# A change to a kernel

A Trainium2 kernel in raw Bass for eight cores. Each change is traced through the code before it is run; then its result is given, and at the end why.

## The inputs

From the reference program:

~~~python
kernel_name = 'mk_seq_preln_d1_jaxref_2048_846929'
def setup_inputs(seed: int = 0):
    np.random.seed(seed)
    _w = jnp.asarray
    def _L0_attn_setup():
        import jax, jax.numpy as jnp
        import numpy as np
        B, T, D, S = (4, 4096, 2048, 2048)
        EPS = 1e-05
        def _rmsnorm(x, w, eps):
            var = jnp.mean(jnp.square(x), axis=-1, keepdims=True)
            return x * jax.lax.rsqrt(var + eps) * w
        def _linear_scan(f, z):
            def step(h, fz):
                f_t, z_t = fz
                h = f_t * h + z_t
                return (h, h)
            h0 = jnp.zeros((f.shape[0], f.shape[2]), dtype=f.dtype)
            fT = jnp.swapaxes(f, 0, 1)
            zT = jnp.swapaxes(z, 0, 1)
            _, hs = jax.lax.scan(step, h0, (fT, zT))
            return jnp.swapaxes(hs, 0, 1)
        key = jax.random.key(seed)
        ks = jax.random.split(key, 10)
        sd = 1.0 / np.sqrt(D)
        ss = 1.0 / np.sqrt(S)
        return {'x': jax.random.normal(ks[0], (B, T, D), dtype=jnp.float32), 'rms_w': jnp.ones((D,), dtype=jnp.float32), 'Wf_w': jax.random.uniform(ks[1], (S, D), minval=-sd, maxval=sd, dtype=jnp.float32), 'Wf_b': jax.random.uniform(ks[2], (S,), minval=-sd, maxval=sd, dtype=jnp.float32), 'Wzg_w': jax.random.uniform(ks[3], (S, D), minval=-sd, maxval=sd, dtype=jnp.float32), 'Wz_w': jax.random.uniform(ks[4], (S, D), minval=-sd, maxval=sd, dtype=jnp.float32), 'Wga_w': jax.random.uniform(ks[5], (S, D), minval=-sd, maxval=sd, dtype=jnp.float32), 'Wgb_w': jax.random.uniform(ks[6], (S, D), minval=-sd, maxval=sd, dtype=jnp.float32), 'Wout_w': jax.random.uniform(ks[7], (D, S), minval=-ss, maxval=ss, dtype=jnp.float32), 'Wout_b': jax.random.uniform(ks[8], (D,), minval=-ss, maxval=ss, dtype=jnp.float32)}
    _L0_attn_in = _L0_attn_setup()
    def _L0_ffn_setup():
        import jax, jax.numpy as jnp
        import numpy as np
        TOPK = 2
        key = jax.random.key(seed)
        ks = jax.random.split(key, 6)
        B, T, H, S, r, ad = (2, 4096, 2048, 32, 16, 32)
        h = jax.random.normal(ks[0], (B, T, H), dtype=jnp.float32)
        Wr = jax.random.normal(ks[1], (S, H), dtype=jnp.float32) * 0.02
        U = jax.random.normal(ks[2], (S, H, r), dtype=jnp.float32) * 0.02
        V = jax.random.normal(ks[3], (S, r, H), dtype=jnp.float32) * 0.02
        attr = jax.random.normal(ks[4], (S, ad), dtype=jnp.float32) * 0.02
        Wa = jax.random.normal(ks[5], (1, ad), dtype=jnp.float32) * 0.02
        return {'h': h, 'Wr': Wr, 'U': U, 'V': V, 'attr': attr, 'Wa': Wa}
    _L0_ffn_in = _L0_ffn_setup()
    _d = {
        "L0_attn_x": _L0_attn_in["x"],
        "L0_attn_rms_w": _L0_attn_in["rms_w"],
        "L0_attn_Wf_w": _L0_attn_in["Wf_w"],
        "L0_attn_Wf_b": _L0_attn_in["Wf_b"],
        "L0_attn_Wzg_w": _L0_attn_in["Wzg_w"],
        "L0_attn_Wz_w": _L0_attn_in["Wz_w"],
        "L0_attn_Wga_w": _L0_attn_in["Wga_w"],
        "L0_attn_Wgb_w": _L0_attn_in["Wgb_w"],
        "L0_attn_Wout_w": _L0_attn_in["Wout_w"],
        "L0_attn_Wout_b": _L0_attn_in["Wout_b"],
        "L0_ffn_Wr": _L0_ffn_in["Wr"],
        "L0_ffn_U": _L0_ffn_in["U"],
        "L0_ffn_V": _L0_ffn_in["V"],
        "L0_ffn_attr": _L0_ffn_in["attr"],
        "L0_ffn_Wa": _L0_ffn_in["Wa"],
    }
    _x0 = _d["L0_attn_x"]
    _d["L0_attn_x"] = jax.random.normal(jax.random.fold_in(jax.random.key(seed), 1), (8, 2048, 2048), dtype=_x0.dtype)
    del _x0
    return _d
~~~

## The kernel

This version passes the check below. Parts that the changes do not touch are left out, as marked.

~~~python
import numpy as np
from contextlib import ExitStack
import concourse.bass as bass
import concourse.mybir as mybir
from concourse.bass_utils import run_bass_kernel_spmd
F32 = mybir.dt.float32
BF16 = mybir.dt.bfloat16
AF = mybir.ActivationFunctionType
ALU = mybir.AluOpType
AX = mybir.AxisListType
EPS = 1e-5
D = T = S = 2048
NE, R, AD = 32, 16, 32
KD = 16
NC = 16
NJ = 8
H = 512
GA, GB, ZG, Z, F = range(5)
A11, S3, A12, A22, S1, S2, S4 = range(7)
B11, T4, B21, B22, T1, T2, T3 = range(7)
BANK_A, BANK_D, BANK_B, BANK_C = range(4)
PRODUCTS = (("P1", A11, B11, BANK_A), ("P6", S2, T2, BANK_D), ("P7", S3, T3, BANK_B),
            ("P5", S1, T1, BANK_C), ("P2", A12, B21, BANK_A), ("P4", A22, T4, BANK_B),
            ("P3", S4, B22, BANK_C))
BANK_OF = {"11": BANK_A, "22": BANK_D, "21": BANK_B, "12": BANK_C}
STEPS = [(p, b, sc) for p, b in ((GA, 0), (GB, 0), (GA, 1), (GB, 1), (ZG, 0), (ZG, 1), (Z, 0), (Z, 1), (F, 0), (F, 1))
         for sc in range(2)]
NS = len(STEPS)
GROUPS = [(0, p, 1) for p in range(5)]
GROUPS += [(j, p, i) for j in range(1, NJ)
           for p, i in ((GA, 0), (GA, 1), (GB, 0), (GB, 1), (ZG, 0), (ZG, 1), (Z, 0), (F, 0), (Z, 1), (F, 1))]
NG = len(GROUPS)
WHEN = {key: g for g, key in enumerate(GROUPS)}
SET_OF = [5 + g if j == 0 else 5 * j + 5 + p for g, (j, p, i) in enumerate(GROUPS)]
NSET = SET_OF[-1] + 1
FIRST = {m: SET_OF.index(m) for m in range(5, NSET)}
LAST = {m: NG - 1 - SET_OF[::-1].index(m) for m in range(5, NSET)}
SUMS_IN = {FIRST[m] - (1 if m <= 10 or m % 5 == F else 2): m for m in range(6, NSET)}
def v_bank(c, n):
    return n if c >= NC - 3 else (4, 5, 6, 4)[n]
def step_bank(h):
    return 2 * ((h // 2) % 2) + h % 2
def base_of(g):
    return 4 * ((g + 1) % 2)
def quarter(step):
    return str(step[1] + 1) + str(step[2] + 1)
BY_DMA = 8
TR_BEHIND = {1: (4,), 3: (5, 6, 7), 5: (8,), 6: (9,), 7: (10,), 8: (11,), 10: (12,), 11: (13,), 13: (14,), 14: (15,)}
STATS_IN = {4: 9, 5: 10, 6: 11, 7: 12, 8: 13, 9: 14, 10: 15}
def tr_bank(c):
    return (4, 6, 0, 2)[c] if c < 4 else 4 + 2 * (c % 2)
QUARTERS = (B11, B21, T4, B22)
WEIGHTS_BEHIND = (3, 4, 7)
class Signal:
    def __init__(self, sem, known, step=1):
        self.sem, self.known, self.step = sem, known, step
        self.n = 0
        self.table = {}
    def mark(self, *key):
        self.n += self.step
        self.table[key] = self.n
        return self.step
    def at(self, *key):
        return self.known[key] if self.known else self.step
def build_program():
    return emit_program(emit_program({})[1])[0]
def emit_program(tables):
    nc = bass.Bass("TRN2", target_bir_lowering=False)
    x_h = nc.dram_tensor("x", [T, D], F32, kind="ExternalInput")
    wp_h = nc.dram_tensor("wp", [5 * NJ * 128, 4096], F32, kind="ExternalInput")
    wo_h = nc.dram_tensor("wo", [4 * 128, KD * 512], F32, kind="ExternalInput")
    u_h = nc.dram_tensor("u", [128, KD * 512], F32, kind="ExternalInput")
    v_h = nc.dram_tensor("v", [128, 4 * D], F32, kind="ExternalInput")
    wr_h = nc.dram_tensor("wr", [128, KD * NE], F32, kind="ExternalInput")
    rmsfb_h = nc.dram_tensor("rmsfb", [128, 2 * KD], F32, kind="ExternalInput")
    woutb_h = nc.dram_tensor("woutb", [1, D], F32, kind="ExternalInput")
    attwa_h = nc.dram_tensor("attwa", [AD, NE + 128], F32, kind="ExternalInput")
    id_h = nc.dram_tensor("idm", [128, 128], F32, kind="ExternalInput")
    out_h = nc.dram_tensor("out", [T, D], F32, kind="ExternalOutput")
    wob_h = nc.dram_tensor("wob", [4 * 128, KD * 512], BF16, kind="Internal")
    ub_h = nc.dram_tensor("ub", [128, KD * 512], BF16, kind="Internal")
    vb_h = nc.dram_tensor("vb", [128, 4 * D], BF16, kind="Internal")
    gs_h = nc.dram_tensor("gs", [8 * 128, 14 * 256], BF16, kind="Internal")
    es = ExitStack()
    E = es.enter_context
    aop = E(nc.sbuf_tensor("aop", [128, 2 * 7 * 8 * H], BF16))
    wset = E(nc.sbuf_tensor("wset", [128, 3 * 7 * 1024], BF16))
    cu = E(nc.sbuf_tensor("cu", [128, 6 * H], F32))
    sg = E(nc.sbuf_tensor("sg", [128, 2 * 2 * 1024], BF16))
    og = E(nc.sbuf_tensor("og", [128, 2 * 2 * 1024], BF16))
    zb = E(nc.sbuf_tensor("zb", [128, 2 * 2 * 1024], BF16))
    fh = E(nc.sbuf_tensor("fh", [128, 4 * 1024], BF16))
    idbf = E(nc.sbuf_tensor("idbf", [128, 128], BF16))
    rmsfb = E(nc.sbuf_tensor("rmsfb_s", [128, 2 * KD], F32))
    wr_sb = E(nc.sbuf_tensor("wr_sb", [128, KD * NE], BF16))
    attwa = E(nc.sbuf_tensor("attwa_s", [AD, NE + 128], F32))
    bout3 = E(nc.sbuf_tensor("bout3", [128, 512], F32))
    awb = E(nc.sbuf_tensor("awb", [128, NE], F32))
    s0 = E(nc.sbuf_tensor("s0", [128, 2], BF16))
    stats = E(nc.sbuf_tensor("stats", [128, 2 * 24], F32))
    lnp = E(nc.sbuf_tensor("lnp", [128, NC * 12], F32))
    l2 = E(nc.sbuf_tensor("l2", [128, 2 * 8], F32))
    rt = E(nc.sbuf_tensor("rt", [128, 2 * 16], F32))
    top8 = E(nc.sbuf_tensor("top8", [128, 2 * 8], F32))
    zap = E(nc.sbuf_tensor("zap", [128, 2 * NE], F32))
    msk = E(nc.sbuf_tensor("msk", [128, 2 * NE], F32))
    pexp = E(nc.sbuf_tensor("pexp", [128, 2 * NE], F32))
    g0 = E(nc.sbuf_tensor("g0", [128, 2 * NE], F32))
    junk = E(nc.sbuf_tensor("junk", [128, 2 * NE], F32))
    ps = [E(nc.psum_tensor(f"ps{i}", [128, 512], F32)) for i in range(8)]
    rmsw, wfb = rmsfb[:, 0:KD], rmsfb[:, KD:2 * KD]
    def a_op(i, op):
        return aop[:, (i * 7 + op) * 8 * H:(i * 7 + op + 1) * 8 * H]
    def w_op(m, op):
        return wset[:, ((m % 3) * 7 + op) * 1024:((m % 3) * 7 + op + 1) * 1024]
    def c_u(g, k):
        return cu[:, ((g % 2) * 3 + k) * H:((g % 2) * 3 + k + 1) * H]
    def block_of(buf, i, q):
        off = (i * 2 + int(q[1]) - 1) * 1024 + (int(q[0]) - 1) * H
        return buf[:, off:off + H]
    def state_of(buf, i, b):
        return buf[:, (i * 2 + b) * 1024:(i * 2 + b + 1) * 1024]
    def fb_of(q):
        off = (int(q[1]) - 1) * 1024 + (int(q[0]) - 1) * H
        return fh[:, off:off + H]
    xin0 = [a_op(i, op).bitcast(F32) for i in range(2) for op in (S1, S2, S4)]
    xn0 = [sg[:, 2048:4096], og[:, 2048:4096], zb[:, 2048:4096]]
    wstage = [a_op(1, op).bitcast(F32) for op in (A11, A12, S3, A22)] + [cu[:, 0:2048], fh[:].bitcast(F32)]
    aop0 = aop[:, 0:7 * 8 * H]
    aop1 = aop[:, 7 * 8 * H:14 * 8 * H]
# ... lines 131 to 146 left out
    def signal(name, step=1):
        signals[name] = Signal(E(nc.semaphore(name)), tables.get(name, {}), step)
        return signals[name]
    xt_ld = [signal(f"xt_ld{b}", 16) for b in range(3)]
    rms_ld = signal("rms_ld", 16)
# ... lines 152 to 154 left out
    x_ld = [signal(f"x_ld{b}", 16) for b in range(6)]
    st_ld = [signal(f"st_ld{b}", 16) for b in range(6)]
    w_ld = [signal(f"w_ld{s}", 16) for s in range(3)]
    cast_st = signal("cast_st", 16)
# ... lines 159 to 167 left out
    pe_aw = signal("pe_aw")
    pe_tr = signal("pe_tr")
    pe_prod = signal("pe_prod")
    pe_wout = signal("pe_wout")
# ... lines 172 to 178 left out
    act_ev = signal("act_ev")
# ... lines 180 to 183 left out
    act_route = signal("act_route")
    dve_init = signal("dve_init")
    dve_ln = signal("dve_ln")
    dve_ev = signal("dve_ev")
    dve_ssum = signal("dve_ssum")
    dve_tsum = signal("dve_tsum")
    dve_u = signal("dve_u")
    dve_gate = signal("dve_gate")
    dve_x1 = signal("dve_x1")
    dve_ln2 = signal("dve_ln2")
    dve_route = signal("dve_route")
    dve_out = signal("dve_out")
    def pool_program(e):
        def load_w(m):
            if m in (3, 4, 5, 6, 7):
                e.wait_ge(pe_prod.sem, pe_prod.at("step", m - 3, 1, 1))
            elif m >= 8:
                e.wait_ge(pe_prod.sem, pe_prod.at(LAST[m - 3], "P3"))
            n = m if m < 5 else m - 5
            e.dma_start(out=wset[:, (m % 3) * 7168:(m % 3) * 7168 + 4096],
                        in_=wp_h[n * 128:(n + 1) * 128, :]).then_inc(w_ld[m % 3].sem, w_ld[m % 3].mark(m))
        def xn_of(c):
            w = lnp[:, c * 12:(c + 1) * 12]
            e.wait_ge(x_ld[c % 6].sem, x_ld[c % 6].at(c))
            e.wait_ge(act_ln.sem, act_ln.at("shift", c))
            if c >= BY_DMA + 3:
                e.wait_ge(xt_ld[c % 3].sem, xt_ld[c % 3].at(c - 3, 1))
            elif c >= 3:
                e.wait_ge(pe_tr.sem, pe_tr.at(c - 3))
            e.tensor_scalar(xn0[c % 3], xin0[c % 6], w[:, 7:8], w[:, 10:11], ALU.mult, ALU.add
                            ).then_inc(pool_xn.sem, pool_xn.mark(c))
        def cast_w(m, q):
            half = QUARTERS[q] // 2
            e.wait_ge(st_ld[2 * m + half].sem, st_ld[2 * m + half].at(m, half))
            e.tensor_copy(w_op(m, QUARTERS[q]), wstage[2 * m + half][:, (QUARTERS[q] % 2) * 1024:(QUARTERS[q] % 2 + 1) * 1024]
                          ).then_inc(pool_w.sem, pool_w.mark(m, q))
        e.dma_start(out=idbf[:], in_=id_h[:, :]).then_inc(idbf_ld.sem, idbf_ld.mark("all"))
        for c in range(NC):
            xn_of(c)
            if c in WEIGHTS_BEHIND:
                for q in range(4):
                    cast_w(WEIGHTS_BEHIND.index(c), q)
            if c in (11, 13):
                load_w(c // 2 - 2)
        for m in range(5, NSET):
            load_w(m)
            if m == 8:
                e.dma_start(out=wr_sb[:], in_=wr_h[:, :]).then_inc(wr_ld.sem, wr_ld.mark("all"))
            if 12 <= m < 28 and m % 4 == 0:
                q = (m - 12) // 4
                e.dma_start(out=wob_h[q * 128:(q + 1) * 128, :], in_=wo_h[q * 128:(q + 1) * 128, :]
                            ).then_inc(cast_st.sem, cast_st.mark("wo", q))
            if m == 28:
                e.dma_start(out=ub_h[:, :], in_=u_h[:, :]).then_inc(cast_st.sem, cast_st.mark("u"))
            if m == 32:
                e.dma_start(out=vb_h[:, :], in_=v_h[:, :]).then_inc(cast_st.sem, cast_st.mark("all"))
    def sync_program(e):
        def load_x(c):
            if c >= 6:
                e.wait_ge(pool_xn.sem, pool_xn.at(c - 6))
            e.dma_start(out=xin0[c % 6], in_=x_h[c * 128:(c + 1) * 128, :]
                        ).then_inc(x_ld[c % 6].sem, x_ld[c % 6].mark(c))
        def transpose_by_dma(c):
            e.wait_ge(pool_xn.sem, pool_xn.at(c))
            i, half, t0 = c // 8, (c // 4) % 2, (c % 4) * 128
            for kh in range(2):
                dst = a_op(i, (A11, A12, S3, A22)[2 * half + kh]).rearrange("p (k t) -> p k t", k=8)
                e.dma_start_transpose(out=dst[:, :, t0:t0 + 128], in_=xn0[c % 3][:, kh * 1024:(kh + 1) * 1024]
                                      ).then_inc(xt_ld[c % 3].sem, xt_ld[c % 3].mark(c, kh))
        for c in range(NC):
            load_x(c)
            if c >= 14:
                transpose_by_dma(c - 6)
            if c in WEIGHTS_BEHIND:
                m = WEIGHTS_BEHIND.index(c)
                for half in range(2):
                    e.dma_start(out=wstage[2 * m + half], in_=wp_h[m * 128:(m + 1) * 128, half * 2048:(half + 1) * 2048]
                                ).then_inc(st_ld[2 * m + half].sem, st_ld[2 * m + half].mark(m, half))
        for c in range(10, NC):
            transpose_by_dma(c)
        gs_v = gs_h.ap().rearrange("(q p) (k t) -> p q k t", p=128, t=256)
        for j in range(NJ - 1):
            for i in range(2):
                for b in range(2):
                    e.wait_ge(dve_gate.sem, dve_gate.at(j, i, "gated", b))
                    e.dma_start(out=gs_v[:, 4 * i:4 * i + 4, 2 * j + b, :],
                                in_=state_of(og, i, b).rearrange("p (q t) -> p q t", q=4)
                                ).then_inc(g_st[2 * i + b].sem, g_st[2 * i + b].mark(j))
        for b in range(2):
            e.wait_ge(g_st[b].sem, g_st[b].at(NJ - 2))
        e.wait_ge(pe_prod.sem, pe_prod.at(LAST[NSET - 3], "P3"))
        load_g(e, 0)
        e.dma_start(out=wset[:, 3584:6656].bitcast(F32), in_=woutb_h[:, 0:1536].to_broadcast([128, 1536])
                    ).then_inc(b_ld.sem, b_ld.mark("012"))
        e.dma_start(out=bout[3], in_=woutb_h[:, 1536:2048].to_broadcast([128, 512])
                    ).then_inc(b_ld.sem, b_ld.mark("all"))
        e.wait_ge(pe_prod.sem, pe_prod.at(LAST[NSET - 2], "P3"))
        load_x2(e, 0)
        e.wait_ge(pe_prod.sem, pe_prod.at(NG - 1, "P3"))
        e.dma_start(out=wo_sb[3], in_=wob_h[384:512, :]).then_inc(wo_ld[3].sem, wo_ld[3].mark("all"))
        e.dma_start(out=u_sb, in_=ub_h[:, :]).then_inc(uv_ld[0].sem, uv_ld[0].mark("all"))
        e.wait_ge(dve_gate.sem, dve_gate.at(NJ - 1, 1, "gated", 1))
        load_x2(e, 1)
        load_g(e, 1)
        def h2t_dma(c):
            e.wait_ge(act_ln2.sem, act_ln2.at("h2", c))
            e.wait_ge(dve_ln2.sem, dve_ln2.at("h2", c))
            if c >= 2:
                e.wait_ge(pe_route.sem, pe_route.at(c - 2, "hu"))
            e.dma_start_transpose(out=h2t[c % 2].rearrange("p (k t) -> p k t", k=KD), in_=h2[c % 2]
                                  ).then_inc(h2t_ld[c % 2].sem, h2t_ld[c % 2].mark(c))
        def gut_dma(c):
            e.wait_ge(dve_route.sem, dve_route.at(c, "gu"))
            if c >= 2:
                e.wait_ge(pe_v.sem, pe_v.at(c - 2, 3))
            e.dma_start_transpose(out=gut[c % 2].rearrange("p (k t) -> p k t", k=4), in_=gu[c % 2]
                                  ).then_inc(gut_ld[c % 2].sem, gut_ld[c % 2].mark(c))
# ... lines 301 to 313 left out
                    for b in range(2, 4):
                        e.wait_ge(g_st[b].sem, g_st[b].at(NJ - 2))
                load_g(e, c // 2 + 2)
            if c >= 2:
                store_out(e, c - 2)
        store_out(e, NC - 2)
        for n in range(4):
            e.wait_ge(dve_out.sem, dve_out.at(NC - 1, n))
            e.dma_start(out=out_h[(NC - 1) * 128:NC * 128, n * 512:(n + 1) * 512],
                        in_=x1[(NC - 1) % 4][:, n * 512:(n + 1) * 512]
                        ).then_inc(out_st[(NC - 1) % 4].sem, out_st[(NC - 1) % 4].mark(NC - 1))
        for c in range(NC - 4, NC):
            e.wait_ge(out_st[c % 4].sem, out_st[c % 4].at(c))
    def load_x2(e, c):
        e.dma_start(out=xin2[c % 2], in_=x_h[c * 128:(c + 1) * 128, :]
                    ).then_inc(x2_ld[c % 2].sem, x2_ld[c % 2].mark(c))
    def load_g(e, q):
        e.dma_start(out=gin[q % 2], in_=gs_h[q * 128:(q + 1) * 128, :]
                    ).then_inc(g_ld[q % 2].sem, g_ld[q % 2].mark(q))
    def store_out(e, c):
        e.wait_ge(dve_out.sem, dve_out.at(c, 3))
        e.dma_start(out=out_h[c * 128:(c + 1) * 128, :], in_=x1[c % 4]
                    ).then_inc(out_st[c % 4].sem, out_st[c % 4].mark(c))
    def wait_evac(e, c):
        e.wait_ge(dve_ev.sem, dve_ev.at(c))
        if c < BY_DMA:
            e.wait_ge(act_ev.sem, act_ev.at(c, KD - 1))
    def tensor_program(e):
        def transpose_x(c):
            e.wait_ge(pool_xn.sem, pool_xn.at(c))
            if c >= 4:
                wait_evac(e, c - 2 if c >= 6 else c - 4)
            for k in range(KD):
                ins = e.transpose(psb[tr_bank(c) + k // 8][:, (k % 8) * 128:(k % 8 + 1) * 128],
                                  xn0[c % 3][:, k * 128:(k + 1) * 128], idbf[:])
            ins.then_inc(pe_tr.sem, pe_tr.mark(c))
        def step(h):
            p, b, sc = STEPS[h]
            if b == 0 and p < 3:
                e.wait_ge(pool_w.sem, pool_w.at(p, 2 * sc + 1))
            elif b == 0 and sc == 0:
                e.wait_ge(w_ld[p % 3].sem, w_ld[p % 3].at(p))
            if h >= 4:
                free(0, STEPS[h - 4][0], 0, quarter(STEPS[h - 4]))
            out = ps[step_bank(h)][:]
            for k in range(KD):
                if h in (0, 4) and k % 8 == 0:
                    for c in range(h, h + 4):
                        if k == 0:
                            e.wait_ge(dve_ev.sem, dve_ev.at(c))
                        else:
                            e.wait_ge(act_ev.sem, act_ev.at(c, KD - 1))
                ins = e.matmul(out, w_op(p, ((B11, T4), (B21, B22))[k // 8][sc])[:, (k % 8) * 128:(k % 8 + 1) * 128],
                               a_op(0, ((A11, A12), (S3, A22))[b][k // 8])[:, (k % 8) * H:(k % 8 + 1) * H],
                               start=(k == 0), stop=(k == KD - 1))
            ins.then_inc(pe_prod.sem, pe_prod.mark("step", p, b, sc))
        def product(g, name, op, wop, bank):
            j, p, i = GROUPS[g]
            m = SET_OF[g]
            out = ps[base_of(g) + bank][:]
            for kk in range(8):
                ins = e.matmul(out, w_op(m, wop)[:, kk * 128:(kk + 1) * 128],
                               a_op(i, op)[:, kk * H:(kk + 1) * H],
                               start=(kk == 0 and name in ("P1", "P6", "P7", "P5")), stop=(kk == 7),
                               skip_group_check=True)
            ins.then_inc(pe_prod.sem, pe_prod.mark(g, name))
        def free(j, p, i, q):
            if p in (GA, ZG, F):
                e.wait_ge(act_gate.sem, act_gate.at(j, p, i, q))
            else:
                e.wait_ge(dve_gate.sem, dve_gate.at(j, p, i, q))
        def bank_free(g, q):
            if g == 1:
                h = NS - 4 + BANK_OF[q]
                free(0, STEPS[h][0], 0, quarter(STEPS[h]))
            elif g >= 2:
                free(*GROUPS[g - 2], q)
        e.wait_ge(idbf_ld.sem, idbf_ld.at("all"))
        for c in range(4):
            transpose_x(c)
        for h in range(NS):
            step(h)
            if h == 17:
                e.wait_ge(att_ld.sem, att_ld.at("all"))
                wait_evac(e, NC - 1)
                e.matmul(ps[7][:, 0:NE], attwa[:, NE:NE + 128], attwa[:, 0:NE], start=True, stop=True
                         ).then_inc(pe_aw.sem, pe_aw.mark("all"))
            for c in TR_BEHIND.get(h, ()):
                if c < BY_DMA:
                    transpose_x(c)
        for g in range(NG):
            j, p, i = GROUPS[g]
            m = SET_OF[g]
            for name, op, wop, bank in PRODUCTS:
                if name == "P1":
                    e.wait_ge(w_ld[m % 3].sem, w_ld[m % 3].at(m))
                    if g == 0:
                        wait_evac(e, NC - 2)
                        wait_evac(e, NC - 1)
                    bank_free(g, "11")
                elif name == "P6":
                    e.wait_ge(dve_tsum.sem, dve_tsum.at(m, "T2"))
                    if g in (0, 5):
                        e.wait_ge(dve_ssum.sem, dve_ssum.at(i, "S2"))
                    bank_free(g, "22")
                elif name == "P7":
                    e.wait_ge(dve_tsum.sem, dve_tsum.at(m, "T3"))
                    if g in (0, 5):
                        e.wait_ge(dve_ssum.sem, dve_ssum.at(i, "S3"))
                    bank_free(g, "21")
                elif name == "P5":
                    if g == 0:
                        e.wait_ge(act_aw.sem, act_aw.at("all"))
                    bank_free(g, "12")
                elif name == "P2":
                    e.wait_ge(act_c1.sem, act_c1.at(g))
                elif name == "P4":
                    e.wait_ge(dve_tsum.sem, dve_tsum.at(m, "T4"))
                    e.wait_ge(dve_u.sem, dve_u.at(g, "u3"))
                elif name == "P3":
                    if g in (0, 5):
                        e.wait_ge(dve_ssum.sem, dve_ssum.at(i, "S4"))
# ... lines 436 to 438 left out
        def transpose_gu(c):
            e.wait_ge(dve_route.sem, dve_route.at(c, "gu"))
            for k in range(4):
                ins = e.transpose(gut_ps[:, k * 128:(k + 1) * 128], gu[c % 2][:, k * 128:(k + 1) * 128], idbf[:])
            ins.then_inc(pe_route.sem, pe_route.mark(c, "gut"))
        def v_of(c, ns):
            if c < NC - 3:
                e.wait_ge(gut_ld[c % 2].sem, gut_ld[c % 2].at(c))
            else:
                e.wait_ge(act_route.sem, act_route.at(c, "gut"))
            for n in ns:
                if c == NC - 3:
                    e.wait_ge(dve_x1.sem, dve_x1.at(NC - 1, n))
                elif c > NC - 3:
                    e.wait_ge(dve_out.sem, dve_out.at(c - 1, n))
                elif n == 3:
                    e.wait_ge(dve_out.sem, dve_out.at(c, 0))
                for k in range(4):
# ... lines 457 to 460 left out
        def transpose_h2(c):
            e.wait_ge(act_ln2.sem, act_ln2.at("h2", c))
            e.wait_ge(dve_ln2.sem, dve_ln2.at("h2", c))
            e.wait_ge(dve_out.sem, dve_out.at(NC - 4, 3))
            for k in range(KD):
                ins = e.transpose(psb[4 + k // 8][:, (k % 8) * 128:(k % 8 + 1) * 128],
                                  h2[c % 2][:, k * 128:(k + 1) * 128], idbf[:])
            ins.then_inc(pe_h2t.sem, pe_h2t.mark(c))
        def scores_and_u(c):
            if c < NC - 2:
                e.wait_ge(h2t_ld[c % 2].sem, h2t_ld[c % 2].at(c))
            else:
                if c == NC - 2:
                    e.wait_ge(act_route.sem, act_route.at(NC - 3, "gut"))
# ... lines 475 to 518 left out
    def wout(e, c, n):
# ... lines 520 to 525 left out
        for k in range(KD):
            if k == KD - 2 and n == 0 and c in (0, 8):
                e.wait_ge(dve_gate.sem, dve_gate.at(NJ - 1, c // 8, "gated", 1))
            if k < KD - 2:
                tokens = gt[:, k * 256 + (c % 2) * 128:k * 256 + (c % 2 + 1) * 128]
            else:
                tokens = state_of(og, c // 8, k - KD + 2)[:, (c % 8) * 128:(c % 8 + 1) * 128]
            ins = e.matmul(ps[n][:], tokens,
# ... lines 534 to 536 left out
    def scalar_program(e):
        def scale_of(c):
            w = lnp[:, c * 12:(c + 1) * 12]
            e.wait_ge(dve_ln.sem, dve_ln.at("stat", c))
            e.activation(w[:, 4:6], w[:, 2:4], AF.Ln).then_inc(act_ln.sem, act_ln.mark("ln", c))
            e.wait_ge(act_ln.sem, act_ln.at("ln", c))
            e.activation(w[:, 6:8], w[:, 4:6], AF.Exp, scale=-0.5).then_inc(act_ln.sem, act_ln.mark("rs", c))
            e.wait_ge(act_ln.sem, act_ln.at("rs", c))
            e.activation(w[:, 9:11], w[:, 6:8], AF.Identity, scale=w[:, 11:12]
                         ).then_inc(act_ln.sem, act_ln.mark("shift", c))
        def evac_of(c):
            i, half, t0 = c // 8, (c // 4) % 2, (c % 4) * 128
            e.wait_ge(pe_tr.sem, pe_tr.at(c))
            for k in range(8, KD):
                dst = a_op(i, (A11, A12, S3, A22)[2 * half + k // 8])
                e.activation(dst[:, (k % 8) * H + t0:(k % 8) * H + t0 + 128],
                             psb[tr_bank(c) + k // 8][:, (k % 8) * 128:(k % 8 + 1) * 128], AF.Identity,
                             scale=rmsw[:, k:k + 1]).then_inc(act_ev.sem, act_ev.mark(c, k))
        def bias_of(c, n):
            if c > 0:
                e.wait_ge(dve_x1.sem, dve_x1.at(c - 1, n))
            e.activation(ps[n][:], bout[n], AF.Identity,
                         bias=lnp[:, c * 12 + 9:c * 12 + 10]).then_inc(act_bias.sem, act_bias.mark(c, n))
        def gate_of(j, p, i, q, bank):
            if p == F:
                blk = 2 * j + int(q[1]) - 1
                if (j, i) != (0, 0):
                    jp, ip = (j, 0) if i else (j - 1, 1)
                    e.wait_ge(dve_gate.sem, dve_gate.at(jp, ip, "scan", int(q[1]) - 1))
                e.activation(fb_of(q), bank[:], AF.Sigmoid, bias=wfb[:, blk:blk + 1]
                             ).then_inc(act_gate.sem, act_gate.mark(j, p, i, q))
                return
            if p == ZG:
                e.wait_ge(dve_gate.sem, dve_gate.at(j, GB, i, q))
            elif j > 0:
                e.wait_ge(dve_gate.sem, dve_gate.at(j - 1, Z, i, q))
            elif i == 1:
                for c in range(NC - 3, NC):
                    e.wait_ge(xt_ld[c % 3].sem, xt_ld[c % 3].at(c, 1))
            e.activation(block_of(sg, i, q), bank[:], AF.Silu if p == GA else AF.Sigmoid
                         ).then_inc(act_gate.sem, act_gate.mark(j, p, i, q))
        def group_gate(g, q):
            if q == "11":
                e.wait_ge(pe_prod.sem, pe_prod.at(g, "P2"))
            else:
                e.wait_ge(dve_u.sem, dve_u.at(g, q))
            gate_of(*GROUPS[g], q, ps[base_of(g) + BANK_OF[q]])
        e.dma_start(out=rmsfb[:], in_=rmsfb_h[:, :]).then_inc(rms_ld.sem, rms_ld.mark("all"))
        e.dma_start(out=attwa[:], in_=attwa_h[:, :]).then_inc(att_ld.sem, att_ld.mark("all"))
        e.wait_ge(dve_init.sem, dve_init.at("junk"))
        e.activation(junk[:, 1:2], junk[:, 0:1], AF.Exp)
        scale_of(0)
        scale_of(1)
        e.wait_ge(rms_ld.sem, rms_ld.at("all"))
        evac_of(0)
        scale_of(2)
        scale_of(3)
        evac_of(1)
        evac_of(2)
        evac_of(3)
        scale_of(4)
        def step_gates(h):
            for k in (h - 1, h):
                p, b, sc = STEPS[k]
                e.wait_ge(pe_prod.sem, pe_prod.at("step", p, b, sc))
                gate_of(0, p, 0, quarter(STEPS[k]), ps[step_bank(k)])
        step_gates(1)
        scale_of(5)
        evac_of(4)
        scale_of(6)
        scale_of(7)
        evac_of(5)
        evac_of(6)
        evac_of(7)
        scale_of(8)
        for h in range(4, NS):
            if h in STATS_IN:
                scale_of(STATS_IN[h])
            if STEPS[h][2] == 1 and STEPS[h][0] in (GA, ZG, F):
                step_gates(h)
        e.wait_ge(pe_aw.sem, pe_aw.at("all"))
        e.activation(awb[:], ps[7][:, 0:NE], AF.Sigmoid).then_inc(act_aw.sem, act_aw.mark("all"))
        for g in range(NG):
            gates = GROUPS[g][1] in (GA, ZG, F)
            e.wait_ge(pe_prod.sem, pe_prod.at(g, "P1"))
            if g >= 2:
                e.wait_ge(dve_u.sem, dve_u.at(g - 2, "u2"))
            e.activation(c_u(g, 0), ps[base_of(g) + BANK_A][:], AF.Identity).then_inc(act_c1.sem, act_c1.mark(g))
            if g == NG - 2:
                for n in range(3):
                    if n == 0:
                        e.wait_ge(cast_st.sem, cast_st.at("all"))
                        e.wait_ge(pe_prod.sem, pe_prod.at(NG - 3, "P3"))
                    e.dma_start(out=wo_sb[n], in_=wob_h[n * 128:(n + 1) * 128, :]
                                ).then_inc(wo_ld[n].sem, wo_ld[n].mark("all"))
            if gates:
                group_gate(g, "22")
                group_gate(g, "11")
                if g == NG - 1:
                    e.wait_ge(b_ld.sem, b_ld.at("all"))
                    for q in ("22", "11", "21", "12"):
                        e.wait_ge(dve_gate.sem, dve_gate.at(NJ - 1, Z, 1, q))
                    for n in range(4):
                        bias_of(0, n)
# ... lines 641 to 656 left out
        def gut_of(c):
            e.wait_ge(pe_route.sem, pe_route.at(c, "gut"))
            if c >= 2:
                e.wait_ge(pe_v.sem, pe_v.at(c - 2, 3))
            e.activation(gut[c % 2], gut_ps, AF.Identity).then_inc(act_route.sem, act_route.mark(c, "gut"))
        def h2t_of(c):
            e.wait_ge(pe_h2t.sem, pe_h2t.at(c))
            if c >= 2:
                e.wait_ge(pe_route.sem, pe_route.at(c - 2, "hu"))
            e.activation(h2t[c % 2][:, 1024:2048], psb[5], AF.Identity
                         ).then_inc(act_ln2.sem, act_ln2.mark("h2t", c))
        def exp_of(c):
            r = rt[:, (c % 2) * 16:(c % 2 + 1) * 16]
            e.wait_ge(dve_route.sem, dve_route.at(c, "msk"))
            e.activation(pexp[:, (c % 2) * NE:(c % 2 + 1) * NE], sc_ps, AF.Exp,
                         bias=r[:, 0:1], accum_out=r[:, 1:2]).then_inc(act_route.sem, act_route.mark(c, "exp"))
# ... lines 673 to 690 left out
    def vector_program(e):
        def stats_of(c):
# ... lines 693 to 705 left out
            e.tensor_scalar_mul(w[:, 11:12], w[:, 0:1], -1.0).then_inc(dve_ln.sem, dve_ln.mark("stat", c))
        def evac_of(c):
            i, half, t0 = c // 8, (c // 4) % 2, (c % 4) * 128
            dst = a_op(i, S3 if half else A11).rearrange("p (k t) -> p k t", k=8)[:, :, t0:t0 + 128]
            e.wait_ge(pe_tr.sem, pe_tr.at(c))
            e.tensor_tensor(dst, psb[tr_bank(c)].rearrange("p (k t) -> p k t", k=8),
                            rmsw[:, 0:8].rearrange("p (k o) -> p k o", o=1).to_broadcast([128, 8, 128]),
                            ALU.mult).then_inc(dve_ev.sem, dve_ev.mark(c))
        def rms_of(c):
            half, t0 = (c // 4) % 2, (c % 4) * 128
            e.wait_ge(xt_ld[c % 3].sem, xt_ld[c % 3].at(c, 1))
            for kh in range(2):
                blk = a_op(1, (A11, A12, S3, A22)[2 * half + kh]).rearrange("p (k t) -> p k t", k=8)[:, :, t0:t0 + 128]
                ins = e.tensor_tensor(blk, blk, rmsw[:, 8 * kh:8 * kh + 8].rearrange("p (k o) -> p k o", o=1
                                      ).to_broadcast([128, 8, 128]), ALU.mult)
            ins.then_inc(dve_ev.sem, dve_ev.mark(c))
        def s_sums_12(i):
            wait_evac(e, 8 * i + 6)
            wait_evac(e, 8 * i + 7)
            e.wait_ge(pool_xn.sem, pool_xn.at(NC - 1))
            e.tensor_tensor(a_op(i, S1), a_op(i, S3), a_op(i, A22), ALU.add
                            ).then_inc(dve_ssum.sem, dve_ssum.mark(i, "S1"))
            e.wait_ge(dve_ssum.sem, dve_ssum.n)
            e.tensor_tensor(a_op(i, S2), a_op(i, S1), a_op(i, A11), ALU.subtract
                            ).then_inc(dve_ssum.sem, dve_ssum.mark(i, "S2"))
            e.wait_ge(dve_ssum.sem, dve_ssum.n)
        def s_sums_34(i):
            if i == 0:
                e.wait_ge(pe_prod.sem, pe_prod.at("step", F, 1, 1))
            e.tensor_tensor(a_op(i, S3), a_op(i, A11), a_op(i, S3), ALU.subtract
                            ).then_inc(dve_ssum.sem, dve_ssum.mark(i, "S3"))
            e.tensor_tensor(a_op(i, S4), a_op(i, A12), a_op(i, S2), ALU.subtract
                            ).then_inc(dve_ssum.sem, dve_ssum.mark(i, "S4"))
        def t_sums(m):
            e.wait_ge(w_ld[m % 3].sem, w_ld[m % 3].at(m))
            e.tensor_tensor(w_op(m, T1), w_op(m, T4), w_op(m, B11), ALU.subtract).then_inc(dve_tsum.sem, dve_tsum.mark(m, "T1"))
            e.tensor_tensor(w_op(m, T3), w_op(m, B22), w_op(m, T4), ALU.subtract).then_inc(dve_tsum.sem, dve_tsum.mark(m, "T3"))
            e.wait_ge(dve_tsum.sem, dve_tsum.n)
            e.tensor_tensor(w_op(m, T2), w_op(m, B22), w_op(m, T1), ALU.subtract).then_inc(dve_tsum.sem, dve_tsum.mark(m, "T2"))
            e.wait_ge(dve_tsum.sem, dve_tsum.n)
            e.tensor_tensor(w_op(m, T4), w_op(m, B21), w_op(m, T2), ALU.subtract).then_inc(dve_tsum.sem, dve_tsum.mark(m, "T4"))
        def gate_of(j, p, i, q, bank):
            if j == 0 and i == 1:
                for c in range(NC - 3, NC):
                    e.wait_ge(xt_ld[c % 3].sem, xt_ld[c % 3].at(c, 1))
            if p == GB:
                e.wait_ge(act_gate.sem, act_gate.at(j, GA, i, q))
                if j > 0:
                    e.wait_ge(g_st[2 * i + int(q[1]) - 1].sem, g_st[2 * i + int(q[1]) - 1].at(j - 1))
                dst = block_of(og, i, q)
            else:
                e.wait_ge(act_gate.sem, act_gate.at(j, ZG, i, q))
                dst = block_of(zb, i, q)
            e.tensor_tensor(dst, bank[:], block_of(sg, i, q), ALU.mult
                            ).then_inc(dve_gate.sem, dve_gate.mark(j, p, i, q))
        def group_gate(g, q):
            if q == "11":
                e.wait_ge(pe_prod.sem, pe_prod.at(g, "P2"))
            else:
                e.wait_ge(dve_u.sem, dve_u.at(g, q))
            gate_of(*GROUPS[g], q, ps[base_of(g) + BANK_OF[q]])
        def scan(j, i, b):
            e.wait_ge(act_gate.sem, act_gate.at(j, F, i, "2" + str(b + 1)))
            e.wait_ge(act_gate.sem, act_gate.at(j, F, i, "1" + str(b + 1)))
            e.wait_ge(dve_gate.sem, dve_gate.n)
            e.tensor_tensor_scan(fh[:, (2 + b) * 1024:(3 + b) * 1024], fh[:, b * 1024:(b + 1) * 1024],
                                 state_of(zb, i, b), s0[:, b:b + 1] if i else 0.0, ALU.mult, ALU.add
                                 ).then_inc(dve_gate.sem, dve_gate.mark(j, i, "scan", b))
        def gated(j, i, b):
            e.wait_ge(dve_gate.sem, dve_gate.at(j, i, "scan", b))
            hb = fh[:, (2 + b) * 1024:(3 + b) * 1024]
            if i == 0:
                e.tensor_copy(s0[:, b:b + 1], hb[:, 1023:1024]).then_inc(dve_gate.sem, dve_gate.mark(j, i, "state", b))
            e.tensor_tensor(state_of(og, i, b), state_of(og, i, b), hb, ALU.mult
                            ).then_inc(dve_gate.sem, dve_gate.mark(j, i, "gated", b))
        e.memset(junk[:], 0.0).then_inc(dve_init.sem, dve_init.mark("junk"))
        for c in range(4):
            stats_of(c)
        e.wait_ge(rms_ld.sem, rms_ld.at("all"))
        for c in range(4):
            evac_of(c)
        stats_of(4)
        stats_of(5)
        stats_of(6)
        evac_of(4)
        stats_of(7)
        evac_of(5)
        evac_of(6)
        evac_of(7)
        def step_gate(h):
            p, b, sc = STEPS[h]
            e.wait_ge(pe_prod.sem, pe_prod.at("step", p, b, sc))
            gate_of(0, p, 0, quarter(STEPS[h]), ps[step_bank(h)])
        step_gate(2)
        step_gate(3)
        stats_of(8)
        for h in range(4, NS):
            if h in STATS_IN:
                stats_of(STATS_IN[h])
            if STEPS[h][0] in (GB, Z):
                step_gate(h)
            for c in TR_BEHIND.get(h, ()):
                rms_of(c)
            if h == 14:
                s_sums_12(1)
                s_sums_34(1)
            if h == 15:
                t_sums(5)
                s_sums_12(0)
        scan(0, 0, 0)
        for g in range(NG):
            j, p, i = GROUPS[g]
            base = base_of(g)
            bank_b, bank_c, bank_d = ps[base + BANK_B], ps[base + BANK_C], ps[base + BANK_D]
            c1, u2, u3 = c_u(g, 0), c_u(g, 1), c_u(g, 2)
            jp, pp, ip = GROUPS[g - 1] if g > 0 else (0, F, 0)
            after = pp == F
            e.wait_ge(pe_prod.sem, pe_prod.at(g, "P6"))
            e.wait_ge(act_c1.sem, act_c1.at(g))
            e.tensor_tensor(u2, bank_d[:], c1, ALU.add).then_inc(dve_u.sem, dve_u.mark(g, "u2"))
            e.wait_ge(pe_prod.sem, pe_prod.at(g, "P7"))
            e.wait_ge(dve_u.sem, dve_u.at(g, "u2"))
            e.tensor_tensor(u3, bank_b[:], u2, ALU.add).then_inc(dve_u.sem, dve_u.mark(g, "u3"))
            e.wait_ge(pe_prod.sem, pe_prod.at(g, "P5"))
            e.wait_ge(dve_u.sem, dve_u.at(g, "u3"))
            e.tensor_tensor(bank_d[:], bank_c[:], u3, ALU.add).then_inc(dve_u.sem, dve_u.mark(g, "22"))
            if after:
                scan(jp, ip, 1)
# ... lines 834 to 914 left out
    def h2t_half(e, c):
        e.wait_ge(pe_h2t.sem, pe_h2t.at(c))
        if c >= 2:
            e.wait_ge(pe_route.sem, pe_route.at(c - 2, "hu"))
        e.tensor_copy(h2t[c % 2][:, 0:1024], psb[4]).then_inc(dve_ln2.sem, dve_ln2.mark("h2t", c))
# ... lines 920 to 933 left out
    def route_tail(e, c):
# ... lines 935 to 956 left out
        if 2 <= c < NC - 1:
            e.wait_ge(gut_ld[c % 2].sem, gut_ld[c % 2].at(c - 2))
        elif c == NC - 1:
            e.wait_ge(pe_route.sem, pe_route.at(c - 2, "gut"))
        e.scalar_tensor_tensor(gu[b].rearrange("p (e r) -> p e r", r=R),
# ... lines 962 to 964 left out
    def add_v(e, c):
        for n in range(4):
            cols = slice(n * 512, (n + 1) * 512)
            e.wait_ge(pe_v.sem, pe_v.at(c, n))
            e.tensor_tensor(x1[c % 4][:, cols], x1[c % 4][:, cols], ps[v_bank(c, n)][:], ALU.add
                            ).then_inc(dve_out.sem, dve_out.mark(c, n))
    with es, nc.Block() as block:
# ... lines 972 to 975 left out
        block.vector(vector_program)
    return nc, {name: s.table for name, s in signals.items()}
def host_layouts(ins):
    order = ("Wga_w", "Wgb_w", "Wzg_w", "Wz_w", "Wf_w")
    f32 = lambda name: np.asarray(ins[name], dtype=np.float32)
    wp = np.empty((NJ, 5, 128, 2, 2, 8, 128), dtype=np.float32)
    for pr, name in enumerate(order):
        W = f32(f"L0_attn_{name}").reshape(NJ, 2, 128, 2, 8, 128)
# ... lines 984 to 996 left out
    idm = np.eye(128, dtype=np.float32)
    return dict(wp=wp, wo=wo, u=u, v=v, wr=wr, rmsfb=rmsfb, woutb=woutb,
                attwa=attwa, idm=idm)
def kernel(**ins):
    x = np.asarray(ins["L0_attn_x"], dtype=np.float32)
    B = x.shape[0]
# ... lines 1003 to 1010 left out
    out = np.stack([np.asarray(res.results[b]["out"]) for b in range(B)], axis=0)
    return out.astype(np.float32)
~~~

## The check

Each version is built for the chip and then run in the instruction-level simulator with its race detector on. The run must end, and the outputs must be finite and agree with the reference within bounds. A version can fail by a data race, a semaphore race, a deadlock, NaN or inf, wrong values, a read of memory that it has not written, or a refusal by the build. The simulator fills memory that was never written with NaN and refuses most reads of bytes that still belong to an earlier tile. The race detector takes semaphore waits and drains, with what follows from them, as order. Queue order serves between TensorE's matmuls and transposes, except in the row-tile case below; on another engine it does not order a compute instruction's write after an earlier compute instruction's read, whatever the distance. It also counts as data races, when nothing orders them, two engines on one PSUM bank and 32-partition quadrant, reads included; two matmuls from different row tiles of one tiling mode into one bank and quadrant; and two Pool instructions in which different Q7 cores both read or both write the same 16 partitions, the cores being counted from each operand's start partition. A wait on an engine's compute instruction covers its earlier compute instructions. Most reads of SBUF or PSUM bytes last written under another tensor's name are refused, padding included.

## Change 1, to the kernel above

~~~diff
--- before.py
+++ after.py
@@ -44,11 +44,11 @@
     return 4 * ((g + 1) % 2)
 def quarter(step):
     return str(step[1] + 1) + str(step[2] + 1)
-BY_DMA = 8
+BY_DMA = (9, 11, 13, 15)
 TR_BEHIND = {1: (4,), 3: (5, 6, 7), 5: (8,), 6: (9,), 7: (10,), 8: (11,), 10: (12,), 11: (13,), 13: (14,), 14: (15,)}
 STATS_IN = {4: 9, 5: 10, 6: 11, 7: 12, 8: 13, 9: 14, 10: 15}
 def tr_bank(c):
-    return (4, 6, 0, 2)[c] if c < 4 else 4 + 2 * (c % 2)
+    return (4, 6, 0, 2)[c] if c < 4 else 4 + 2 * (c % 2) if c < 8 else 4 + c % 4
 QUARTERS = (B11, B21, T4, B22)
 WEIGHTS_BEHIND = (3, 4, 7)
 class Signal:
@@ -206,7 +206,7 @@
             w = lnp[:, c * 12:(c + 1) * 12]
             e.wait_ge(x_ld[c % 6].sem, x_ld[c % 6].at(c))
             e.wait_ge(act_ln.sem, act_ln.at("shift", c))
-            if c >= BY_DMA + 3:
+            if c - 3 in BY_DMA:
                 e.wait_ge(xt_ld[c % 3].sem, xt_ld[c % 3].at(c - 3, 1))
             elif c >= 3:
                 e.wait_ge(pe_tr.sem, pe_tr.at(c - 3))
@@ -243,24 +243,20 @@
                 e.wait_ge(pool_xn.sem, pool_xn.at(c - 6))
             e.dma_start(out=xin0[c % 6], in_=x_h[c * 128:(c + 1) * 128, :]
                         ).then_inc(x_ld[c % 6].sem, x_ld[c % 6].mark(c))
-        def transpose_by_dma(c):
+        for c in range(NC):
+            load_x(c)
+            if c in WEIGHTS_BEHIND:
+                m = WEIGHTS_BEHIND.index(c)
+                for half in range(2):
+                    e.dma_start(out=wstage[2 * m + half], in_=wp_h[m * 128:(m + 1) * 128, half * 2048:(half + 1) * 2048]
+                                ).then_inc(st_ld[2 * m + half].sem, st_ld[2 * m + half].mark(m, half))
+        for c in BY_DMA:
             e.wait_ge(pool_xn.sem, pool_xn.at(c))
             i, half, t0 = c // 8, (c // 4) % 2, (c % 4) * 128
             for kh in range(2):
                 dst = a_op(i, (A11, A12, S3, A22)[2 * half + kh]).rearrange("p (k t) -> p k t", k=8)
                 e.dma_start_transpose(out=dst[:, :, t0:t0 + 128], in_=xn0[c % 3][:, kh * 1024:(kh + 1) * 1024]
                                       ).then_inc(xt_ld[c % 3].sem, xt_ld[c % 3].mark(c, kh))
-        for c in range(NC):
-            load_x(c)
-            if c >= 14:
-                transpose_by_dma(c - 6)
-            if c in WEIGHTS_BEHIND:
-                m = WEIGHTS_BEHIND.index(c)
-                for half in range(2):
-                    e.dma_start(out=wstage[2 * m + half], in_=wp_h[m * 128:(m + 1) * 128, half * 2048:(half + 1) * 2048]
-                                ).then_inc(st_ld[2 * m + half].sem, st_ld[2 * m + half].mark(m, half))
-        for c in range(10, NC):
-            transpose_by_dma(c)
         gs_v = gs_h.ap().rearrange("(q p) (k t) -> p q k t", p=128, t=256)
         for j in range(NJ - 1):
             for i in range(2):
@@ -336,12 +332,14 @@
                     ).then_inc(out_st[c % 4].sem, out_st[c % 4].mark(c))
     def wait_evac(e, c):
         e.wait_ge(dve_ev.sem, dve_ev.at(c))
-        if c < BY_DMA:
+        if c not in BY_DMA:
             e.wait_ge(act_ev.sem, act_ev.at(c, KD - 1))
     def tensor_program(e):
         def transpose_x(c):
             e.wait_ge(pool_xn.sem, pool_xn.at(c))
-            if c >= 4:
+            if c >= 10:
+                wait_evac(e, c - 4)
+            elif c >= 4:
                 wait_evac(e, c - 2 if c >= 6 else c - 4)
             for k in range(KD):
                 ins = e.transpose(psb[tr_bank(c) + k // 8][:, (k % 8) * 128:(k % 8 + 1) * 128],
@@ -399,8 +397,9 @@
                 e.matmul(ps[7][:, 0:NE], attwa[:, NE:NE + 128], attwa[:, 0:NE], start=True, stop=True
                          ).then_inc(pe_aw.sem, pe_aw.mark("all"))
             for c in TR_BEHIND.get(h, ()):
-                if c < BY_DMA:
-                    transpose_x(c)
+                if c in BY_DMA:
+                    continue
+                transpose_x(c)
         for g in range(NG):
             j, p, i = GROUPS[g]
             m = SET_OF[g]
@@ -571,7 +570,8 @@
             elif j > 0:
                 e.wait_ge(dve_gate.sem, dve_gate.at(j - 1, Z, i, q))
             elif i == 1:
-                for c in range(NC - 3, NC):
+                e.wait_ge(pe_tr.sem, pe_tr.at(NC - 2))
+                for c in (NC - 3, NC - 1):
                     e.wait_ge(xt_ld[c % 3].sem, xt_ld[c % 3].at(c, 1))
             e.activation(block_of(sg, i, q), bank[:], AF.Silu if p == GA else AF.Sigmoid
                          ).then_inc(act_gate.sem, act_gate.mark(j, p, i, q))
@@ -612,6 +612,9 @@
         for h in range(4, NS):
             if h in STATS_IN:
                 scale_of(STATS_IN[h])
+            for c in TR_BEHIND.get(h, ()):
+                if c not in BY_DMA:
+                    evac_of(c)
             if STEPS[h][2] == 1 and STEPS[h][0] in (GA, ZG, F):
                 step_gates(h)
         e.wait_ge(pe_aw.sem, pe_aw.at("all"))
@@ -746,7 +749,8 @@
             e.tensor_tensor(w_op(m, T4), w_op(m, B21), w_op(m, T2), ALU.subtract).then_inc(dve_tsum.sem, dve_tsum.mark(m, "T4"))
         def gate_of(j, p, i, q, bank):
             if j == 0 and i == 1:
-                for c in range(NC - 3, NC):
+                e.wait_ge(pe_tr.sem, pe_tr.at(NC - 2))
+                for c in (NC - 3, NC - 1):
                     e.wait_ge(xt_ld[c % 3].sem, xt_ld[c % 3].at(c, 1))
             if p == GB:
                 e.wait_ge(act_gate.sem, act_gate.at(j, GA, i, q))
@@ -805,7 +809,10 @@
             if STEPS[h][0] in (GB, Z):
                 step_gate(h)
             for c in TR_BEHIND.get(h, ()):
-                rms_of(c)
+                if c in BY_DMA:
+                    rms_of(c)
+                else:
+                    evac_of(c)
             if h == 14:
                 s_sums_12(1)
                 s_sums_34(1)
~~~

### Trace

1. The hunks, in order.
- `BY_DMA` becomes `(9, 11, 13, 15)`; `tr_bank` for c >= 8 becomes `4 + c % 4`, over PSUM banks 4 to 7.
- Pool `xn_of`: chooses between `xt_ld` and `pe_tr` for the reuse of `xn0[c % 3]`.
- Sync: all `load_x` first, then DMA transposes of four chunks into `a_op(1, ...)`.
- `wait_evac`: the ACT half is waited for every chunk not in `BY_DMA`.
- `transpose_x`: for c >= 10 it waits `wait_evac(c - 4)`; PE now transposes 8, 10, 12, 14.
- ACT and DVE `gate_of` at j=0, i=1: wait `pe_tr(14)` and `xt_ld` for 13 and 15.
- ACT loop: `evac_of(c)` for 8, 10, 12, 14. DVE loop: `evac_of` or `rms_of`.

2. Banks. `tr_bank`: 8 gives 4 (banks 4, 5), 10 gives 6 (6, 7), 12 gives 4, 14 gives 6. Step banks are `2 * ((h // 2) % 2) + h % 2`, so 0 to 3. The steps and the transposes keep apart.

3. Does chunk 10 overwrite chunk 7's banks too early? Chunk 7 used 6 and 7, and `transpose_x(10)` waits only for evac 6. But `step(4)` waits `dve_ev.at(c)` and `act_ev.at(c, KD - 1)` for c = 4 to 7, and PE runs step 4 before the transposes behind step 7. That closes it. Chunk 8 (bank 4, last used by 6) closes the same way. Chunk 12 waits for evac 8, chunk 14 for evac 10, both halves; these are the exact previous users.

4. `xn0` slots. `xn_of(11)` reuses slot 2 after chunk 8: `pe_tr.at(8)`. `xn_of(12)` reuses slot 0 after 9: `xt_ld[0].at(9, 1)` = 32. `xn_of(13)`: `pe_tr.at(10)`. `xn_of(14)`: `xt_ld[2].at(11, 1)`. `xn_of(15)`: `pe_tr.at(12)`. Each names the true reader.

5. Semaphore `xt_ld[0]` counts 9 (16, 32) and 15 (48, 64). Could 15's increments meet the wait for 32? DMA 15 waits `pool_xn.at(15)`, behind Pool's own wait for 32 in `xn_of(12)`. The 32 is complete by then. `xt_ld[1]` and `xt_ld[2]` hold one chunk each.

6. Deadlock? Sync's loop ends with `load_x(15)` waiting for `pool_xn.at(9)`. Pool reaches 9 with `pe_tr(6)`, x loads and `shift` 9, none of which needs a DMA transpose. `xn_of(12)` needs DMA 9, which needs `pool_xn(9)` only. `load_w(3)` on Pool waits for step 5, `load_w(4)` for step 7; PE before those needs chunk 8 at most before step 7, and chunk 8 precedes `load_w(3)`. ACT at h=5 waits `pe_tr(8)` before `step_gates(5)`; PE's step 5 needs gate (GA, "12") from `step_gates(1)`, already issued. At h=7, `evac_of(10)` needs `shift(10)`, made at h=5. At h=10, `evac_of(12)` needs `shift(12)`, made at h=7; at h=13, `shift(14)` came at h=9. No cycle.

7. Evacuation destinations. `wstage` 0 to 3 lie in `a_op(1, A11)`, `A12`, `S3`, `A22`. `evac_of(8)` writes A11 and A12 after `pe_tr(8)`, which follows `pool_xn(8)`, which follows the casts behind chunk 7 on Pool. Closed. DVE `rms_of(9)` and ACT's evac write different token columns. `s_sums_12(1)` waits evac 14 on both engines and `dve_ev(15)`, which cover the earlier chunks. Closed.

8. The i=1 gates write upper halves of `sg`, `og`, `zb`, over `xn0`. `pe_tr(14)` covers PE's earlier reads, and `xt_ld` for 13 and 15 covers the last DMA reads; 9 and 11 are covered through Pool's waits before xn 12 and 14.

9. Other users of banks 4 to 7: the attention-weight matmul at h == 17. PE runs `wait_evac(e, NC - 1)` and then `e.matmul(ps[7][:, 0:NE], ...)`. With c = 15 in `BY_DMA`, this waits only `dve_ev.at(15)`. The ACT half is skipped.
Who last used bank 7? `transpose_x(14)` writes `psb[6 + k // 8]`, so k = 8 to 15 fall in bank 7, and ACT's `evac_of(14)` reads `psb[tr_bank(c) + k // 8]`, bank 7, with `act_ev.mark(14, k)`. (`psb`'s definition is left out; its use as the bank views of `ps` is taken from the printed indexing.) Before the change, no chunk after 7 went through PSUM.

10. Is there an indirect order from ACT's evac 14 to that matmul? ACT runs it at h=13; its next instructions are `step_gates(17)`. Waits on the PE after the transpose of 14:
- step 14: `free` of STEPS[10], ZG "21"; step 15: ZG "22". Both come from ACT's `step_gates(11)`, before evac 14.
- steps 16 and 17: `dve_gate` of Z "11" and "12", i.e. DVE steps 12 and 13. Their `gate_of` waits for ZG gates on ACT, again before evac 14. Step 16 also waits `w_ld[1].at(4)`, from a Pool DMA that waited for step 7.
- `att_ld`: a load issued at ACT's start.
- `dve_ev.at(15)`: DVE runs `evac_of(14)`, `step_gate(14)`, `rms_of(15)`. `rms_of(15)` waits `xt_ld[0].at(15, 1)`, which goes back to `pool_xn(15)`, then `pe_tr(12)` and `shift(15)`; ACT makes `shift(15)` at h=10.

None of these reaches ACT's h=13 instructions.

11. Does DVE itself wait for ACT's evac 14? Yes: `s_sums_12(1)` calls `wait_evac(e, 14)`. But it runs after `rms_of(15)`, so `dve_ev(15)` may be signalled before it. The first DVE gate after it is step 15's, which PE waits for in step 19. Group 0's `wait_evac(e, NC - 2)` comes after step 19 too. Both are later than the matmul behind step 17.

12. So the TensorE write of `ps[7][:, 0:NE]` and the eight ScalarE reads of bank 7 in `evac_of(14)` are unordered. They share partitions and overlap in bytes for the first column blocks; the rest share bank and quadrants. The Trainium skill's PSUM page says that TensorE writing and ScalarE reading one bank and quadrant together is a collision, and that guarding must go by bank and quadrant. In time ACT has about four steps of matmuls to finish, but the check counts waits, not elapsed time.

13. Ranking. The missing ACT wait before the attention-weight matmul is the one fault found, present on every schedule as a missing order. Values would likely be right in simulated time, so wrong numbers are not the first expectation. The forecast is a data race on PSUM bank 7.

Verdict before the run: it fails with a data race (chance of passing: 4 in 100).

### Result

The version failed with a data race.

~~~text
PsumBankConflict: PSUM bank conflict (core 0): PE WRITE(ps7) and the earlier Activation READ(ps7) both use PSUM bank 7, partitions 0-31, and nothing orders them: the earlier instruction is Activation instruction #155 and engine PE is only synchronized with Activation instructions through #147.
Prior Instruction I-453 : ACT Activation out=[dt.bfloat16@aop_set+44800:[[57344, 128], [1, 128]]] in=[dt.bfloat16@ps7_set+896:[[1024, 128], [1, 128]], 0, dt.float32@rmsfb_s_set+15:[[32, 128], [1, 1]], 0] func=ActivationFunctionType.Identity  update:S[act_ev]++1
Current Instruction I-2401 :  PE Matmult out=[dt.float32@ps7_set:[[512, 128], [1, 32]]] in=[dt.float32@attwa_s_set:[[160, 32], [1, 32]], dt.float32@attwa_s_set+32:[[160, 32], [1, 128]]] start_tensor_calc=True stop_tensor_calc=True tile_size=(32, 128) tile_position=(0, 0)  update:S[pe_aw]++1
~~~

## Trying a fix

Steps 9 to 12 found this fault. Activation #155 reads `ps7` at 896 with scale column 15: the k = 15 read of `evac_of(14)`. PE is ordered only through #147, before its eight reads. The attention matmul needs `act_ev` of chunk 14; `wait_evac(e, NC - 2)` before it supplies that.

~~~diff
--- before.py
+++ after.py
@@ -394,4 +394,5 @@
             if h == 17:
                 e.wait_ge(att_ld.sem, att_ld.at("all"))
+                wait_evac(e, NC - 2)
                 wait_evac(e, NC - 1)
                 e.matmul(ps[7][:, 0:NE], attwa[:, NE:NE + 128], attwa[:, 0:NE], start=True, stop=True
~~~

The added wait takes PE past both halves of chunk 14's evacuation, so bank 7 is free when the matmul writes it. The new risk is a cycle: ACT evacuates 14 at h=13, needing only `pe_tr.at(14)`, which PE issues behind step 13, and gates already made. No cycle results. Group 0 already uses the same wait. The remaining risk is a second fault hidden behind this first report, in left-out lines or slot reuse; the printed reuse orders appear closed. Chance of passing: 88 in 100.

The patched version passed the check.

The run confirms that `wait_evac(e, NC - 2)` removes the reported conflict, and the check found no second fault behind it; the patched version was not run on a chip. The patch is a cure. It gives up the freedom of the attention-weight matmul, and of step 18 behind it, to start before `evac_of(14)` ends. The kept `wait_evac(e, NC - 1)` orders more than bank 7 needs, since chunk 15 has no PSUM tile.

## Why change 1 failed

The deciding rule is in the check and on the Trainium skill's PSUM page: two engines on one bank and quadrant must be ordered. In the kernel before the change, chunks from 8 on used no PSUM, and `act_ev.at(c, KD - 1)` in `step(4)` covered chunk 7, the last in bank 7. On a chip, by that page, an overlap raises a collision and can give ScalarE wrong data; no wait excludes such an overlap here (not run).

The trace in hindsight. The forecast of the trace was right. Step 9 found the skipped ACT half, step 10 found no wait on TensorE that reaches `evac_of(14)`, and step 11 placed the waits that do reach it after the matmul.

Step 12 is false in "overlap in bytes for the first column blocks": the matmul writes 32 fp32, 128 bytes per partition, and one transposed block is 128 bf16, 256 bytes, so it overlaps half of the k = 8 block alone. The reported read, k = 15, shares the bank without sharing bytes.

Step 9 took the meaning of `psb`, which is left out, from its use; the message's `ps7_set+896` confirms it. The patched version passed with that one wait added, as steps 9 to 11 imply.

To carry over. When a change moves some chunks between a DMA path and a PSUM path, recheck each wait that names the last chunk before another use of the bank: the waits and drains before that use, with what follows from them, must together reach the last access to that bank and quadrant by every other engine that uses them.
